# A change to a kernel

A Trainium2 kernel in raw Bass. Each change is traced through the code before it is run; then its result is given, and at the end why.

## The inputs

From the reference program:

~~~python
kernel_name = 'mk_conv_seq_d2_conv_nchw128_r4_8f1e76'
~~~

The reference program's inputs, by name, type and shape:

~~~text
x: float32 [8, 32, 32, 32]
L0_conv_ln1_g: float32 [32]
L0_conv_ln1_b: float32 [32]
L0_conv_scale: float32 [1]
L0_conv_q1: float32 [32, 32, 1, 1]
L0_conv_q3: float32 [32, 32, 3, 3]
L0_conv_k1: float32 [32, 32, 1, 1]
L0_conv_k3: float32 [32, 32, 3, 3]
L0_conv_v1: float32 [32, 32, 1, 1]
L0_conv_v3: float32 [32, 32, 3, 3]
L0_conv_o_w: float32 [32, 32, 1, 1]
L0_conv_ln2_g: float32 [32]
L0_conv_ln2_b: float32 [32]
L0_conv_g1: float32 [64, 32, 1, 1]
L0_conv_g3: float32 [64, 64, 3, 3]
L0_conv_i1: float32 [64, 32, 1, 1]
L0_conv_i3: float32 [64, 64, 3, 3]
L0_conv_r1: float32 [32, 64, 1, 1]
L1_conv_conv1_w: float32 [32, 32, 3, 3]
L1_conv_conv1_b: float32 [32]
L1_conv_conv2_w: float32 [32, 32, 3, 3]
L1_conv_conv2_b: float32 [32]
L1_conv_mask_w: float32 [32, 32, 3, 3]
L1_conv_mask_b: float32 [32]
L1_conv_q_w: float32 [32, 32, 1, 1]
L1_conv_q_b: float32 [32]
L1_conv_k_w: float32 [32, 32, 1, 1]
L1_conv_k_b: float32 [32]
L1_conv_v_w: float32 [32, 32, 1, 1]
L1_conv_v_b: float32 [32]
~~~

## The kernel

This version passes the check below. Parts that the changes do not touch are left out, as marked.

~~~python
from contextlib import ExitStack
import concourse.bass as bass
from concourse import mybir
F32 = mybir.dt.float32
BF16 = mybir.dt.bfloat16
ALU = mybir.AluOpType
ACT = mybir.ActivationFunctionType
AX = mybir.AxisListType
P = 128
B, C, H, W = 8, 32, 32, 32
PAIRS = B // 2
R = P // C
RH = H // R
BLK = RH * W
PW = W + 2
PLANE = (H + 2) * W
D = 4
EC = 64
EPS = 1e-5
SLOPE = 0.2
BANK = 512
TH, TW = 4, 8
KH, KW = TH + 2, TW + 2
KEYS = KH * KW
TA, TB = RH // TH, W // TW
UNITS = 2 * TA * TB
UPB = UNITS // 2
KSLOT = 64
# ... lines 29 to 31 left out
V_BC1, V_BC2, V_BM, V_BQ, V_BK, V_BV, V_SCALE, V_LN, V_OW = 0, 1, 2, 3, 4, 5, 6, 7, 7 + 4 * W
V_END = V_OW + D * C
class Signal:
    def __init__(self, sem, per_pair, start):
        self.sem, self.per_pair, self.start = sem, per_pair, start
    def at(self, pair, k):
        assert k or self.start, self.sem
        return pair * self.per_pair + (k + self.start)
    def before(self, pair):
        return self.at(pair, 0)
    def done(self, pair):
        return self.at(pair, self.per_pair)
def build(nc, x, shape_consts, vectors, w1_qkv, w3_qkv, w1_gi, w3_gi, conv_w, l1_qkv, r1_t, out):
    with ExitStack() as ctx:
        def sb(name, shape, dt=F32):
            return ctx.enter_context(nc.sbuf_tensor(name, shape, dt))
# ... lines 48 to 50 left out
        def signal(name, per_pair, start=0):
            signals.append(Signal(sem(name), per_pair, start))
            return signals[-1]
        ps = ctx.enter_context(nc.psum_tensor("ps", [P, 8, BANK], F32))
        kc = sb("kc", [P, K_END])
        vec = sb("vec", [P, V_END])
# ... lines 57 to 67 left out
        win_bf = sb("win_bf", [P, UPB * KEYS], BF16)
        inv_scale = sb("inv_scale", [P, 1])
# ... lines 70 to 76 stand in the diff
        ln1_out = sb("ln1_out", [P, 2, BLK])
        ln2_out = sb("ln2_out", [P, 2, BLK])
        act_in = sb("act_in", [P, 2, BLK])
        sh_ln1 = sb("sh_ln1", [P, 2, PLANE])
# ... lines 81 to 90 stand in the diff
        sc_d = sb("sc_d", [P, 2 * D])
        sm = sb("sm", [P, 4, 2 * D])
# ... lines 93 to 97 left out
        hn = sb("hn", [P, 2, BLK])
        hc = sb("hc", [P, 2, BLK])
        st6 = sb("st6", [P, 2, 6])
        st = sb("st", [P, 2, 2])
        sts = sb("sts", [P, 8, 2])
        th = sb("th", [P, 2 * BLK])
        msk = sb("msk", [P, 2 * BLK])
        omm = sb("omm", [P, 2 * BLK])
        xm = sb("xm", [P, 2, RH + 2, PW])
        q_bd = sb("q_bd", [P, UNITS, R, TH * TW])
        k_h = sb("k_h", [P, 2, RH + 2, PW])
# ... lines 109 to 114 stand in the diff
        res = sb("res", [P, 2 * BLK])
        dif = sb("dif", [P, 2 * BLK])
# ... lines 117 to 128 stand in the diff
        g_v4_sb = signal("v4_in_sbuf", 1)
        g_gram = signal("gram_in_psum", 1, start=1)
# ... lines 131 to 134 left out
        g_x1 = signal("x1_done", 1)
        g_i = signal("gate_info_in_psum", 4, start=1)
        g_gelu = signal("gelu_done", 4)
        g_gi = signal("gated", 4, start=1)
        g_r1 = signal("r1_in_psum", 1, start=1)
        g_x2 = signal("x2_done", 1, start=1)
        g_xw = signal("key_windows", 2 * TA)
        g_c1 = signal("conv1_in_psum", 1, start=1)
        g_c1_sb = signal("conv1_in_sbuf", 1)
        g_in = signal("inorm_steps", 8)
        g_avg = signal("inorm_averages", 2, start=1)
        g_inr = signal("inorm_rstd", 1)
        g_act = signal("inorm_applied", 2, start=1)
        g_lr = signal("lrelu_done", 1, start=1)
        g_mk = signal("mask_in_psum", 1)
# ... lines 150 to 156 stand in the diff
        g_q_sb = signal("q_in_sbuf", 4)
        g_k_sb = signal("k_in_sbuf", 2)
        g_v_sb = signal("v_in_sbuf", 2)
        g_s = signal("sims_in_psum", 1, start=1)
# ... lines 161 to 170 left out
        x_dram = x.rearrange("b c (r q) w -> r c b (q w)", r=R)
        out_dram = out.rearrange("b c (r q) w -> r c b (q w)", r=R)
        def alone(engine):
            engine.wait_ge(s_zero, Z_PADS)
        def flat(t):
# ... lines 176 to 203 stand in the diff
            sp.dma_start(w1b[:, :], w1_gi).then_inc(s_w, 16)
            sp.dma_start(w3b[:, :, :, :], w3_gi).then_inc(s_w, 16)
            for g in signals:
# ... lines 207 to 263 stand in the diff
        def _(pool):
            for t in (sh_ln1, sh_ln2, sh_x2, sh_in, xm):
                nc.gpsimd.memset(t[:], 0.0).then_inc(s_zero, 1)
# ... lines 267 to 275 stand in the diff
                nc.gpsimd.tensor_tensor(sts[:, 6, :], sts[:, 4, :], neg_half[:, 0:2], ALU.pow)\
                  .then_inc(g_inr.sem, 1)
            def residual(pair):
                pool.wait_ge(g_xm.sem, g_xm.at(pair, 1))
                pool.wait_ge(g_fin.sem, g_fin.before(pair))
# ... lines 281 to 283 left out
                pool.wait_ge(g_x2.sem, g_x2.done(pair))
                nc.gpsimd.tensor_tensor(res[:, :], out1[:, :], flat(x2[:, :, :]), ALU.add)\
# ... lines 286 to 298 stand in the diff
            inorm_rstd(PAIRS - 1)
            residual(PAIRS - 1)
        @block.scalar
        def _(act):
            act.dma_start(kc[:, :], shape_consts).then_inc(s_consts, 16)
            act.wait_ge(s_zero_bd, 3)
            act.dma_start(w_conv[0:3 * C, :, :, :], conv_w).then_inc(s_diag, 16)
            for r in range(R):
# ... lines 307 to 321 stand in the diff
                nc.scalar.activation(qk_t[:, i, :], ps[:, i, :], ACT.Copy).then_inc(g_qkt_sb.sem, 1)
            def v4_evac(pair):
                act.wait_ge(g_v4.sem, g_v4.done(pair))
# ... lines 325 to 330 stand in the diff
            def gelu(pair, n):
                act.wait_ge(g_i.sem, g_i.at(pair, n + 1))
                act.wait_ge(g_gi.sem, g_gi.before(pair))
                nc.scalar.activation(gate[EC:P, n, :], ps[0:EC, GI_BANKS[n], :], ACT.Gelu).then_inc(g_gelu.sem, 1)
            def conv1_evac(pair):
                act.wait_ge(g_c1.sem, g_c1.done(pair))
                act.wait_ge(g_act.sem, g_act.before(pair))
                nc.scalar.activation(hc[:, :, :].rearrange("p i m -> p (i m)"), ps[:, 4, :], ACT.Identity,
                                     bias=vec[:, V_BC1:V_BC1 + 1]).then_inc(g_c1_sb.sem, 1)
            def inorm_apply(pair):
                act.wait_ge(g_in.sem, g_in.done(pair))
                act.wait_ge(g_lr.sem, g_lr.before(pair))
                for i in range(2):
                    nc.scalar.activation(hn[:, i, :], hc[:, i, :], ACT.Identity,
                                         bias=sts[:, 7, i:i + 1], scale=sts[:, 6, i:i + 1])\
                      .then_inc(g_act.sem, 1)
            def tanh_mask(pair):
                act.wait_ge(g_mk.sem, g_mk.done(pair))
                act.wait_ge(g_xm.sem, g_xm.before(pair))
                act.wait_ge(g_res.sem, g_res.before(pair))
                nc.scalar.activation(th[:, :], ps[:, 6, :], ACT.Tanh, bias=half_bm[:, 0:1], scale=0.5)\
                  .then_inc(g_th.sem, 1)
            def out1_evac(pair):
                act.wait_ge(g_c2.sem, g_c2.done(pair))
                act.wait_ge(g_fin.sem, g_fin.before(pair))
                act.wait_ge(g_res.sem, g_res.before(pair))
                nc.scalar.activation(out1[:, :], ps[:, 7, :], ACT.Identity, bias=vec[:, V_BC2:V_BC2 + 1])\
                  .then_inc(g_o1.sem, 1)
# ... lines 359 to 365 stand in the diff
                                         bias=vec[rows, V_BQ:V_BQ + 1]).then_inc(g_q_sb.sem, 1)
            def k_evac(pair):
                act.wait_ge(g_k.sem, g_k.done(pair))
                for i in range(2):
                    nc.scalar.activation(k_h[:, i, :, :].rearrange("p y x -> p (y x)"),
                                         ps[:, 5 + i, 0:(RH + 2) * PW], ACT.Identity,
                                         bias=vec[:, V_BK:V_BK + 1]).then_inc(g_k_sb.sem, 1)
            def key_windows(pair):
                act.wait_ge(g_halo.sem, g_halo.done(pair))
                act.wait_ge(g_v.sem, g_v.before(pair))
                for ia in range(2 * TA):
                    i, a = ia // TA, ia % TA
                    for b in range(TB):
                        ins = nc.scalar.activation(
                            xw[:, TB * ia + b, :].rearrange("p (y x) -> p y x", x=KW),
                            xm[:, i, TH * a:TH * a + KH, TW * b:TW * b + KW], ACT.Copy)
                    ins.then_inc(g_xw.sem, 1)
            def window_exp(pair):
                act.wait_ge(g_sm.sem, g_sm.at(pair, 2))
                nc.scalar.activation(prob[:, :, 0:KEYS], prob[:, :, 0:KEYS], ACT.Exp).then_inc(g_we.sem, 1)
            def probs_t(pair):
                act.wait_ge(g_pv.sem, g_pv.before(pair))
                for t in range(2):
                    act.wait_ge(g_t.sem, g_t.at(pair, t + 1))
                    for h in range(2):
                        rows = slice(KSLOT * h, KSLOT * h + KSLOT)
                        nc.scalar.activation(p_t[rows, 4 * R * t:4 * R * t + 4 * R, h, :],
                                             ps[rows, (7, 4)[t], :].rearrange("p (q m) -> p q m", m=TH * TW),
                                             ACT.Copy).then_inc(g_t_sb.sem, 1)
            act.wait_ge(s_consts, 32)
            act.wait_ge(s_wready, 8)
            def ln1_planes(pair):
                planes("ln1", ln1_out, sh_ln1, g_ln[0], g_v4, pair)
            def ln2_planes(pair):
                planes("ln2", ln2_out, sh_ln2, g_ln[1], g_i, pair)
            def x2_planes(pair):
                planes("x2", x2, sh_x2, g_x2, g_c1, pair)
# ... lines 403 to 444 stand in the diff
            ln1_planes(1)
            with act.Fori(0, PAIRS - 2) as pair:
                step(pair, True)
            step(PAIRS - 2, False)
            last = PAIRS - 1
            conv1_evac(last)
            inorm_apply(last)
            in_planes(last)
            tanh_mask(last)
            out1_evac(last)
            q_evac(last)
            k_evac(last)
            key_windows(last)
            window_exp(last)
            probs_t(last)
        @block.vector
        def _(dve):
# ... lines 462 to 468 left out
            nc.vector.reciprocal(inv_scale[:, :], vec[:, V_SCALE:V_SCALE + 1]).then_inc(s_wready, 1)
# ... lines 470 to 477 left out
              .then_inc(s_wready, 1)
            gi_f = ps[0:3 * C, 1, 0:6 * EC].rearrange("p (m y o) -> p m y o", m=2, o=EC)
# ... lines 480 to 525 stand in the diff
            sm3 = [sm[:, k, :].rearrange("p (i e) -> p i e", e=D) for k in range(3)]
            def per_image(col):
                return sm[:, 3, col:col + 2].unsqueeze(2).broadcast_to([P, 2, D])
            def head_scores(pair):
                g = g_score
                dve.wait_ge(g_gram.sem, g_gram.done(pair))
                eq = kc[:, K_EQ:K_EQ + C].unsqueeze(1).broadcast_to([P, 2 * D, C])
                nc.vector.tensor_tensor(sc_m[:, :, :], ps[:, 3, 0:2 * P].rearrange("p (e c) -> p e c", c=C),
                                        eq, ALU.mult).then_inc(g.sem, 1)
                dve.wait_ge(g.sem, g.at(pair, 1))
                nc.vector.reduce_sum(sc_d[:, :], sc_m[:, :, :], AX.X).then_inc(g.sem, 1)
            def head_max(pair):
                g = g_score
                dve.wait_ge(g_rep.sem, g_rep.done(pair))
                nc.vector.tensor_scalar(sm[:, 0, :], ps[:, 3, 2 * P:2 * P + 2 * D], inv_scale[:, 0:1], None,
                                        ALU.mult).then_inc(g.sem, 1)
                dve.wait_ge(g.sem, g.at(pair, 3))
                nc.vector.reduce_max(sm[:, 3, 0:2], sm3[0], AX.X).then_inc(g.sem, 1)
                dve.wait_ge(g.sem, g.at(pair, 4))
                nc.vector.tensor_tensor(sm3[1], sm3[0], per_image(0), ALU.subtract).then_inc(g.sem, 1)
            def head_mix(pair):
                g = g_score
                dve.wait_ge(g_pexp.sem, g_pexp.done(pair))
                nc.vector.reduce_sum(sm[:, 3, 2:4], sm3[2], AX.X).then_inc(g.sem, 1)
# ... lines 550 to 552 left out
                nc.vector.tensor_tensor(sm3[0], sm3[2], per_image(4), ALU.mult).then_inc(g.sem, 1)
# ... lines 554 to 563 left out
                sel = kc[:, K_SELJ:K_SELJ + R].unsqueeze(2).broadcast_to([P, R, C])
                for i in range(2):
                    mul = nc.vector.tensor_tensor(mix[:, i, :, :], sel,
                                                  mix_s[:, i, :].unsqueeze(1).broadcast_to([P, R, C]), ALU.mult)
# ... lines 568 to 574 stand in the diff
            def ln2_apply(pair):
                ln_apply(1, ln2_out, "ln2", pair)
                planes("ln2", ln2_out, sh_ln2, g_ln[1], g_i, pair)
            def gated(pair, n):
                dve.wait_ge(g_gelu.sem, g_gelu.at(pair, n + 1))
                dve.wait_ge(g_r1.sem, g_r1.before(pair))
                nc.vector.tensor_tensor(gi[EC * (n % 2):EC * (n % 2) + EC, n // 2, :], ps[EC:P, GI_BANKS[n], :],
                                        gate[EC:P, n, :], ALU.mult).then_inc(g_gi.sem, 1)
            def x2_sum(pair):
                dve.wait_ge(g_r1.sem, g_r1.done(pair))
                dve.wait_ge(g_res.sem, g_res.before(pair))
                planes_read("x2", pair)
                nc.vector.tensor_tensor(flat(x2[:, :, :]), ps[:, 1, :], flat(x1[:, :, :]),
                                        ALU.add)\
                  .then_inc(g_x2.sem, 1)
            def inorm(pair):
                g = g_in
                dve.wait_ge(g_c1_sb.sem, g_c1_sb.done(pair))
                dve.wait_ge(g_avg.sem, g_avg.before(pair))
                for i in range(2):
                    ins = nc.vector.bn_stats(st6[:, i, :], hc[:, i, :])
                ins.then_inc(g.sem, 1)
                dve.wait_ge(g.sem, g.at(pair, 1))
                nc.vector.memset(sts[:, 3, :], 0.0)
                for i in range(2):
                    ins = nc.vector.bn_aggr(st[:, i, :], st6[:, i, :])
                ins.then_inc(g.sem, 1)
            def inorm_mean(pair):
                g = g_in
                dve.wait_ge(g_avg.sem, g_avg.at(pair, 1))
                nc.vector.tensor_copy(sts[:, 0, :], ps[:, 5, 0:2]).then_inc(g.sem, 1)
                dve.wait_ge(g.sem, g.at(pair, 3))
                nc.vector.tensor_tensor(sts[:, 1, :], st[:, :, 0], sts[:, 0, :], ALU.subtract).then_inc(g.sem, 1)
                dve.wait_ge(g.sem, g.at(pair, 4))
                for i in range(2):
                    ins = nc.vector.scalar_tensor_tensor(
                        out=sts[:, 2, i:i + 1], in0=sts[:, 1, i:i + 1], scalar=sts[:, 1, i:i + 1],
                        in1=st[:, i, 1:2], op0=ALU.mult, op1=ALU.add)
                ins.then_inc(g.sem, 1)
            def inorm_var(pair):
                g = g_in
                dve.wait_ge(g_avg.sem, g_avg.at(pair, 2))
                nc.vector.tensor_scalar(sts[:, 4, :], ps[:, 5, 2:4], EPS, None, ALU.add).then_inc(g.sem, 1)
                dve.wait_ge(g_inr.sem, g_inr.done(pair))
                for i in range(2):
                    ins = nc.vector.scalar_tensor_tensor(
                        out=sts[:, 7, i:i + 1], in0=sts[:, 0, i:i + 1], scalar=-1.0,
                        in1=sts[:, 6, i:i + 1], op0=ALU.mult, op1=ALU.mult)
                ins.then_inc(g.sem, 2)
            def lrelu(pair):
                dve.wait_ge(g_c2.sem, g_c2.before(pair))
                dve.wait_ge(g_act.sem, g_act.done(pair))
                planes_read("in", pair)
                dve.wait_ge(g_xm.sem, g_xm.before(pair))
                nc.vector.scalar_tensor_tensor(out=flat(act_in[:, :, :]), in0=flat(hn[:, :, :]), scalar=SLOPE,
                                               in1=flat(hn[:, :, :]), op0=ALU.mult, op1=ALU.max)\
                  .then_inc(g_lr.sem, 1)
            def masked(pair):
                dve.wait_ge(g_th.sem, g_th.done(pair))
# ... lines 634 to 643 stand in the diff
                for h in range(2):
                    nc.vector.tensor_copy(v_t[:, 4 * h:4 * h + 4, :].rearrange("p u m -> p (u m)"),
                                          ps[:, (7, 4)[h], :]).then_inc(g_v_sb.sem, 1)
            def window_softmax(pair):
                g = g_sm
                sims = ps[:, 5:7, 0:UPB * KEYS].rearrange("p b (u k) -> p b u k", k=KEYS)
                pr4 = prob[:, :, 0:KEYS].rearrange("p (b u) k -> p b u k", b=2)
                dve.wait_ge(g_s.sem, g_s.done(pair))
                dve.wait_ge(g_t.sem, g_t.before(pair))
                nc.vector.reduce_max(wsm[:, 0, :].rearrange("p (b u) -> p b u", b=2), sims, AX.X)\
                  .then_inc(g.sem, 1)
                dve.wait_ge(g.sem, g.at(pair, 1))
                nc.vector.tensor_tensor(pr4, sims, wsm[:, 0, :].rearrange("p (b u) -> p b u", b=2)
                                        .unsqueeze(3).broadcast_to([P, 2, UPB, KEYS]), ALU.subtract)\
                  .then_inc(g.sem, 1)
            def window_probs(pair):
                g = g_sm
                dve.wait_ge(g_we.sem, g_we.done(pair))
                nc.vector.reduce_sum(wsm[:, 1, :], prob[:, :, 0:KEYS], AX.X).then_inc(g.sem, 1)
                dve.wait_ge(g.sem, g.at(pair, 3))
                nc.vector.reciprocal(wsm[:, 2, :], wsm[:, 1, :]).then_inc(g.sem, 1)
                dve.wait_ge(g.sem, g.at(pair, 4))
                nc.vector.tensor_tensor(prob[:, :, 0:KEYS], prob[:, :, 0:KEYS], wsm[:, 2, :].unsqueeze(2)
                                        .broadcast_to([P, UNITS, KEYS]), ALU.mult)\
                  .then_inc(g.sem, 1)
            def final(pair):
# ... lines 670 to 672 left out
                nc.vector.scalar_tensor_tensor(out=dif[:, :], in0=ps[:, 5, :], scalar=vec[:, V_BV:V_BV + 1],
                                               in1=out1[:, :], op0=ALU.add, op1=ALU.subtract).then_inc(g.sem, 1)
                dve.wait_ge(g.sem, g.at(pair, 1))
                dve.wait_ge(g_res.sem, g_res.done(pair))
                nc.vector.tensor_tensor(dif[:, :], dif[:, :], omm[:, :], ALU.mult).then_inc(g.sem, 1)
                dve.wait_ge(g.sem, g.at(pair, 2))
                dve.wait_ge(g_out.sem, g_out.before(pair))
                nc.vector.tensor_tensor(flat(out_s[:, :, :]), dif[:, :], res[:, :], ALU.add).then_inc(g.sem, 1)
# ... lines 681 to 683 left out
            def lrelu_all(pair):
                lrelu(pair)
                planes("in", act_in, sh_in, g_lr, g_c2, pair)
# ... lines 687 to 714 stand in the diff
            ln_var(0, 0)
            ln1_apply(0)
            head_scores(0)
# ... lines 718 to 733 left out
            last = PAIRS - 1
            inorm(last)
            inorm_mean(last)
# ... lines 737 to 742 stand in the diff
            final(last)
        @block.tensor
        def _(pe):
# ... lines 746 to 763 left out
            pe.wait_ge(s_diag, 16 * (1 + R + 2))
            pe.wait_ge(s_consts, 32)
            def block_conv(planes, bank, weight):
                for dy in range(3):
                    for r in range(R):
                        mm = nc.tensor.matmul(ps[C * r:C * r + C, bank, :], weight(dy),
                                              plane(planes)[:, :, RH * r + dy:RH * r + dy + RH, 0:W],
# ... lines 771 to 777 stand in the diff
                if i == 1:
                    pe.wait_ge(g_x2.sem, g_x2.before(pair))
# ... lines 780 to 797 left out
            def gram(pair):
                for i in range(2):
                    pe.wait_ge(g_qkt_sb.sem, g_qkt_sb.at(pair, i + 1))
                    t = qk_t[:, i, :].rearrange("p (h m k) -> p h m k", h=2, m=2)
                    for h in range(2):
                        mm = nc.tensor.matmul(ps[:, 3, P * i:P * i + P], t[:, h, 1, :], t[:, h, 0, :],
                                              start=(h == 0), stop=(h == 1))
                mm.then_inc(g_gram.sem, 1)
            def by_head(pair):
                pe.wait_ge(g_score.sem, g_score.at(pair, 2))
                nc.tensor.matmul(ps[:, 3, 2 * P:2 * P + 2 * D], kc[:, K_HEAD:K_HEAD + P], sc_d[:, :],
                                 start=True, stop=True).then_inc(g_rep.sem, 1)
            def attn_out(pair):
                pe.wait_ge(g_score.sem, g_score.done(pair))
                pe.wait_ge(g_v4_sb.sem, g_v4_sb.done(pair))
                for i in range(2):
                    mm = nc.tensor.matmul(ps[:, 0, BLK * i:BLK * i + BLK],
                                          mix[:, i, :, :].rearrange("p j o -> p (j o)"), v4[:, i, :],
                                          start=True, stop=True)
                mm.then_inc(g_y.sem, 1)
            def gate_info(pair, i):
                xs = plane(sh_ln2)
                planes_ready("ln2", pair)
                pe.wait_ge(g_x1.sem, g_x1.done(pair))
                for h in range(2):
# ... lines 823 to 827 left out
                    mm.then_inc(g_i.sem, 1)
# ... lines 829 to 834 left out
            def conv1(pair):
                planes_ready("x2", pair)
                pe.wait_ge(g_t_sb.sem, g_t_sb.before(pair))
                block_conv(sh_x2, 4, lambda dy: w_conv[:, 0, dy, :]).then_inc(g_c1.sem, 1)
            def average_mean(pair):
                avg = kc[:, K_AVG:K_AVG + P]
                pe.wait_ge(g_in.sem, g_in.at(pair, 2))
                pe.wait_ge(g_fin.sem, g_fin.before(pair))
                nc.tensor.matmul(ps[:, 5, 0:2], avg, st[:, :, 0], start=True, stop=True).then_inc(g_avg.sem, 1)
            def average_var(pair):
# ... lines 845 to 853 stand in the diff
                for ia in range(2 * TA):
                    i, a = ia // TA, ia % TA
                    rhs = xm[:, i, 1 + TH * a:1 + TH * a + TH, 1:1 + W]\
                        .rearrange("p y (b x) -> p b y x", x=TW)
                    mm = nc.tensor.matmul(ps[:, 4, P * ia:P * ia + P], w_bd[:, 0, :], rhs, start=True, stop=True)
                mm.then_inc(g_q.sem, 1)
            def window_k(pair):
                pe.wait_ge(g_halo.sem, g_halo.done(pair))
                pe.wait_ge(g_in.sem, g_in.at(pair, 6))
# ... lines 863 to 867 left out
            def window_v(pair):
                pe.wait_ge(g_o1.sem, g_o1.done(pair))
                pe.wait_ge(g_q_sb.sem, g_q_sb.done(pair))
                pe.wait_ge(g_xw.sem, g_xw.done(pair))
                for u in range(UNITS):
                    half, t = u % 2, u // 2
                    mm = nc.tensor.matmul(ps[KSLOT * half:KSLOT * half + KEYS, (7, 4)[t // 4],
                                             P * (t % 4):P * (t % 4) + P],
                                          xw[:, u, :], w_bd[:, 2, :], start=True, stop=True)
                mm.then_inc(g_v.sem, 1)
            def window_scores(pair):
                pe.wait_ge(g_k_sb.sem, g_k_sb.done(pair))
                for bank in range(2):
                    nc.tensor.matmul(ps[:, 5 + bank, 0:UPB * KEYS], ident_bf[:, :], win_bf[:, :],
                                     start=True, stop=False, skip_group_check=True)
                for r in range(0, R, 2):
                    rows = slice(C * r, C * r + 2 * C)
# ... lines 885 to 891 left out
                mm.then_inc(g_s.sem, 1)
# ... lines 893 to 912 left out
            def step(pair, more):
                qk(pair + 1, 0)
# ... lines 915 to 930 stand in the diff
                window_out(pair)
# ... lines 932 to 943 left out
            step(PAIRS - 2, False)
            last = PAIRS - 1
# ... lines 946 to 951 stand in the diff
            window_v(last)
            window_scores(last)
            probs_transposed(last)
# ... lines 955 to 1010 left out
~~~

## The check

Each version is built for the chip and then run in the instruction-level simulator with its race detector on. The run must end, and the outputs must be finite and agree with the reference within bounds. A version can fail by a data race, a semaphore race, a deadlock, NaN or inf, wrong values, a read of memory that it has not written, or a refusal by the build. The simulator fills memory that was never written with NaN and refuses most reads of bytes that still belong to an earlier tile.

## Change 1, to the kernel above

~~~diff
--- before.py
+++ after.py
@@ -70,7 +70,8 @@
         half_bm = sb("half_bm", [P, 1])
         ones = sb("ones", [P, 2 * BLK])
         neg_half = sb("neg_half", [P, 2 * RH])
-        x_in = sb("x_in", [P, 2, BLK])
+        x_norm = sb("x_norm", [P, 2, BLK])
+        x_res = sb("x_res", [P, 2, BLK])
         x1 = sb("x1", [P, 2, BLK])
         x2 = sb("x2", [P, 2, BLK])
         out_s = sb("out_s", [P, 2, BLK])
@@ -81,10 +82,8 @@
         sh_ln2 = sb("sh_ln2", [3 * C, 2, PLANE])
         sh_x2 = sb("sh_x2", [P, 2, PLANE])
         sh_in = sb("sh_in", [P, 2, PLANE])
-        ln_c = sb("ln_c", [P, 2 * RH, W])
-        ln_d = sb("ln_d", [P, 2 * RH, W])
-        ln_q = sb("ln_q", [P, 2 * RH, W])
-        ln_s = sb("ln_s", [P, 4, 2 * RH])
+        ln_c, ln_d, ln_q = [[sb(f"{t}_{n}", [P, 2 * RH, W]) for n in (1, 2)] for t in ("ln_c", "ln_d", "ln_q")]
+        ln_s = [sb(f"ln_s_{n}", [P, 4, 2 * RH]) for n in (1, 2)]
         qk_t = sb("qk_t", [P, 2, BANK])
         v4 = sb("v4", [P, 2, BLK])
         sc_m = sb("sc_m", [P, 2 * D, C])
@@ -109,6 +108,7 @@
         xw = sb("xw", [P, UNITS, KEYS])
         v_t = sb("v_t", [P, UNITS // 2, P])
         prob = sb("prob", [P, UNITS, KSLOT])
+        table_in = sb("table_in", [P, 1])
         wsm = sb("wsm", [P, 3, UNITS])
         p_t = sb("p_t", [P, UNITS // 2 * R, 2, TH * TW])
         out1 = sb("out1", [P, 2 * BLK])
@@ -117,12 +117,14 @@
         s_consts, s_w, s_diag = sem("s_consts"), sem("s_w"), sem("s_diag")
         s_zero, s_zero_bd = sem("s_zero"), sem("s_zero_bd")
         s_fold, s_wready = sem("s_fold"), sem("s_wready")
-        g_x = signal("x_loaded", 16 * R)
+        g_xn = signal("x_for_norm_loaded", 16 * R)
+        g_x = signal("x_for_sum_loaded", 16 * R)
         g_ln = [signal("ln1_steps", 7), signal("ln2_steps", 7)]
         g_sq = [signal("ln1_squares", 1), signal("ln2_squares", 1)]
         g_rs = [signal("ln1_rstd", 1), signal("ln2_rstd", 1)]
-        planes_by = {n: [signal(f"{n}_planes_dma", 16 * R, start=1), signal(f"{n}_planes_dve", 1, start=1),
-                         signal(f"{n}_planes_act", 1, start=1)] for n in ("ln1", "ln2", "x2", "in")}
+        planes_by = {n: {e: signal(f"{n}_planes_{e}", 16 * R if e == "dma" else 1, start=1)
+                         for e in (("dma",) if n == "ln1" else ()) + ("dve", "act")}
+                     for n in ("ln1", "ln2", "x2", "in")}
         g_qkt = signal("qkt_in_psum", 2)
         g_qkt_sb = signal("qkt_in_sbuf", 2)
         g_v4 = signal("v4_in_psum", 1, start=1)
@@ -150,7 +152,7 @@
         g_c2 = signal("conv2_in_psum", 1, start=1)
         g_th = signal("tanh_done", 1)
         g_xm = signal("masked_steps", 2, start=1)
-        g_halo = signal("halo_loaded", 2 * 16, start=1)
+        g_halo = signal("halo_copied", 1)
         g_q = signal("q_in_psum", 1)
         g_k = signal("k_in_psum", 1)
         g_v = signal("v_in_psum", 1, start=1)
@@ -176,28 +178,22 @@
             return t.rearrange("p i m -> p (i m)")
         def plane(t):
             return t[:, :, :].rearrange("p i (y x) -> p i y x", x=W)
-        def shift_copies(copy, src, planes, s, last):
+        def shift_copies(copy, src, planes, s, row_blocks):
             cut_left, cut_right = max(1 - s, 0), max(s - 1, 0)
             n = W - cut_left - cut_right
-            for r in range(R):
-                rows = slice(C * r, C * r + C)
+            for r in row_blocks:
                 ins = copy(plane(planes)[C * s:C * s + C, :, 1 + RH * r:1 + RH * r + RH, cut_left:cut_left + n],
-                           src[rows, :, :].rearrange("p i (y x) -> p i y x", x=W)
+                           src[C * r:C * r + C, :, :].rearrange("p i (y x) -> p i y x", x=W)
                            [:, :, :, cut_right:cut_right + n])
-            if last:
-                ins.then_inc(last.sem, 1)
+            return ins
         Z_PADS = 7
         @block.sync
         def _(sp):
-            def load_x(pair):
+            def load(dst, loaded, pair):
                 for r in range(R):
-                    sp.dma_start(x_in[C * r:C * r + C, :, :],
-                                 x_dram[r][:, bass.ts(pair, 2), :]).then_inc(g_x.sem, 16)
-            def spread(src, planes, done):
-                for r in range(R):
-                    start = (1 + RH * r) * W
-                    sp.dma_start(planes[C:2 * C, :, start:start + BLK], src[C * r:C * r + C]).then_inc(done.sem, 16)
-            load_x(0)
+                    sp.dma_start(dst[C * r:C * r + C, :, :],
+                                 x_dram[r][:, bass.ts(pair, 2), :]).then_inc(loaded.sem, 16)
+            load(x_norm, g_xn, 0)
             sp.dma_start(vec[:, :], vectors).then_inc(s_consts, 16)
             sp.dma_start(w1a[:, :], w1_qkv).then_inc(s_w, 16)
             sp.dma_start(w3a[:, :, :, :], w3_qkv).then_inc(s_w, 16)
@@ -207,57 +203,41 @@
                 if g.start:
                     sp.sem_inc(g.sem, g.start)
             sp.wait_ge(s_zero, Z_PADS)
+            load(x_res, g_x, 0)
             def ln1_planes(pair):
                 sp.wait_ge(g_v4.sem, g_v4.before(pair))
                 sp.wait_ge(g_ln[0].sem, g_ln[0].done(pair))
-                spread(ln1_out, sh_ln1, planes_by["ln1"][0])
-            def ln2_planes(pair):
-                sp.wait_ge(g_ln[1].sem, g_ln[1].done(pair))
-                sp.wait_ge(g_i.sem, g_i.before(pair))
-                spread(ln2_out, sh_ln2, planes_by["ln2"][0])
-            def x2_planes(pair):
-                sp.wait_ge(g_x2.sem, g_x2.done(pair))
-                alone(sp)
-                sp.wait_ge(g_c1.sem, g_c1.before(pair))
-                spread(x2, sh_x2, planes_by["x2"][0])
-            def in_planes(pair):
-                alone(sp)
-                sp.wait_ge(g_lr.sem, g_lr.done(pair))
-                spread(act_in, sh_in, planes_by["in"][0])
-            def halo(pair):
-                sp.wait_ge(g_xm.sem, g_xm.at(pair, 2))
-                sp.dma_start(xm[C:P, :, 0, :], xm[0:P - C, :, RH, :]).then_inc(g_halo.sem, 16)
-                sp.dma_start(xm[0:P - C, :, RH + 1, :], xm[C:P, :, 1, :]).then_inc(g_halo.sem, 16)
+                for r in range(R):
+                    start = (1 + RH * r) * W
+                    sp.dma_start(sh_ln1[C:2 * C, :, start:start + BLK], ln1_out[C * r:C * r + C])\
+                      .then_inc(planes_by["ln1"]["dma"].sem, 16)
             def store(pair):
                 alone(sp)
                 sp.wait_ge(g_fin.sem, g_fin.done(pair))
                 for r in range(R):
                     sp.dma_start(out_dram[r][:, bass.ts(pair, 2), :], out_s[C * r:C * r + C, :, :])\
                       .then_inc(g_out.sem, 16)
-            def load_next(pair):
+            def load_norm(pair):
                 alone(sp)
-                sp.wait_ge(g_x1.sem, g_x1.done(pair))
-                load_x(pair + 1)
+                sp.wait_ge(g_ln[0].sem, g_ln[0].at(pair - 1, 2))
+                load(x_norm, g_xn, pair)
+            def load_res(pair):
+                alone(sp)
+                sp.wait_ge(g_x1.sem, g_x1.done(pair - 1))
+                load(x_res, g_x, pair)
             def step(pair, more):
-                in_planes(pair)
                 if more:
-                    load_next(pair + 1)
-                ln2_planes(pair + 1)
-                halo(pair)
-                x2_planes(pair + 1)
-                if more:
+                    load_norm(pair + 2)
                     ln1_planes(pair + 2)
+                    load_res(pair + 2)
                 store(pair)
             ln1_planes(0)
-            load_next(0)
-            ln2_planes(0)
-            x2_planes(0)
+            load_norm(1)
+            load_res(1)
             ln1_planes(1)
             with sp.Fori(0, PAIRS - 2) as pair:
                 step(pair, True)
             step(PAIRS - 2, False)
-            in_planes(PAIRS - 1)
-            halo(PAIRS - 1)
             store(PAIRS - 1)
             sp.wait_ge(g_out.sem, g_out.done(PAIRS - 1))
         @block.gpsimd
@@ -267,9 +247,10 @@
             nc.gpsimd.memset(neg_half[:, :], -0.5).then_inc(s_zero, 1)
             nc.gpsimd.memset(ones[:, :], 1.0).then_inc(s_zero, 1)
             pool.wait_ge(s_zero, Z_PADS)
-            def rstd(g, rs, pair):
+            def rstd(n, pair):
+                g, rs = g_ln[n], g_rs[n]
                 pool.wait_ge(g.sem, g.at(pair, 5))
-                nc.gpsimd.tensor_tensor(ln_s[:, 3, :], ln_s[:, 2, :], neg_half[:, :], ALU.pow)\
+                nc.gpsimd.tensor_tensor(ln_s[n][:, 3, :], ln_s[n][:, 2, :], neg_half[:, :], ALU.pow)\
                   .then_inc(rs.sem, 1)
             def inorm_rstd(pair):
                 pool.wait_ge(g_in.sem, g_in.at(pair, 6))
@@ -286,13 +267,13 @@
                   .then_inc(g_res.sem, 1)
             def step(pair, more):
                 inorm_rstd(pair)
-                rstd(g_ln[1], g_rs[1], pair + 1)
+                if more:
+                    rstd(0, pair + 2)
+                rstd(1, pair + 1)
                 residual(pair)
-                if more:
-                    rstd(g_ln[0], g_rs[0], pair + 2)
-            rstd(g_ln[0], g_rs[0], 0)
-            rstd(g_ln[1], g_rs[1], 0)
-            rstd(g_ln[0], g_rs[0], 1)
+            rstd(0, 0)
+            rstd(1, 0)
+            rstd(0, 1)
             with pool.Fori(0, PAIRS - 2) as pair:
                 step(pair, True)
             step(PAIRS - 2, False)
@@ -307,15 +288,18 @@
                 act.dma_start(w_bd[C * r:C * r + C, :, C * r:C * r + C], l1_qkv).then_inc(s_diag, 16)
             for h in range(2):
                 act.dma_start(w_r1[EC * h:EC * h + EC, h, :], r1_t).then_inc(s_diag, 16)
-            def squares(g, sq, pair):
+            def squares(n, pair):
+                g, sq = g_ln[n], g_sq[n]
                 act.wait_ge(g.sem, g.at(pair, 2))
-                nc.scalar.activation(ln_q[:, :, :], ln_c[:, :, :], ACT.Square).then_inc(sq.sem, 1)
+                nc.scalar.activation(ln_q[n][:, :, :], ln_c[n][:, :, :], ACT.Square).then_inc(sq.sem, 1)
             def act_copy(o, i):
                 return nc.scalar.activation(o, i, ACT.Copy)
             def planes(name, src, dst, src_ready, reader, pair):
                 act.wait_ge(src_ready.sem, src_ready.done(pair))
                 act.wait_ge(reader.sem, reader.before(pair))
-                shift_copies(act_copy, src, dst, 2, planes_by[name][2])
+                if name != "ln1":
+                    shift_copies(act_copy, src, dst, 1, (R - 1,))
+                shift_copies(act_copy, src, dst, 2, range(R)).then_inc(planes_by[name]["act"].sem, 1)
             def qk_t_evac(pair, i):
                 act.wait_ge(g_qkt.sem, g_qkt.at(pair, i + 1))
                 act.wait_ge(g_gram.sem, g_gram.before(pair))
@@ -325,6 +309,8 @@
                 act.wait_ge(g_y.sem, g_y.before(pair))
                 nc.scalar.activation(v4[:, :, :].rearrange("p i m -> p (i m)"), ps[:, 2, :], ACT.Copy)\
                   .then_inc(g_v4_sb.sem, 1)
+            def load_exp_table():
+                nc.scalar.activation(table_in[:, :], vec[:, V_SCALE:V_SCALE + 1], ACT.Exp)
             def head_exp(pair):
                 act.wait_ge(g_score.sem, g_score.at(pair, 5))
                 nc.scalar.activation(sm[:, 2, :], sm[:, 1, :], ACT.Exp).then_inc(g_pexp.sem, 1)
@@ -359,7 +345,7 @@
             def q_evac(pair):
                 act.wait_ge(g_q.sem, g_q.done(pair))
                 act.wait_ge(g_s.sem, g_s.before(pair))
-                for r in range(R):
+                for r in range(R // 2):
                     rows = slice(C * r, C * r + C)
                     nc.scalar.activation(q_bd[rows, :, r, :],
                                          ps[rows, 4, :].rearrange("p (u m) -> p u m", u=UNITS), ACT.Identity,
@@ -403,42 +389,43 @@
             def in_planes(pair):
                 planes("in", act_in, sh_in, g_lr, g_c2, pair)
             def step(pair, more):
+                load_exp_table()
+                qk_t_evac(pair + 1, 0)
                 conv1_evac(pair)
-                qk_t_evac(pair + 1, 0)
                 qk_t_evac(pair + 1, 1)
+                head_exp(pair + 1)
                 inorm_apply(pair)
+                v4_evac(pair + 1)
                 in_planes(pair)
-                v4_evac(pair + 1)
-                head_exp(pair + 1)
+                if more:
+                    squares(0, pair + 2)
                 tanh_mask(pair)
+                q_evac(pair)
+                squares(1, pair + 1)
+                k_evac(pair)
                 out1_evac(pair)
-                q_evac(pair)
-                squares(g_ln[1], g_sq[1], pair + 1)
-                k_evac(pair)
                 key_windows(pair)
                 ln2_planes(pair + 1)
                 window_exp(pair)
                 gelu(pair + 1, 0)
                 gelu(pair + 1, 1)
+                probs_t(pair)
                 if more:
-                    squares(g_ln[0], g_sq[0], pair + 2)
-                probs_t(pair)
+                    ln1_planes(pair + 2)
                 gelu(pair + 1, 2)
                 gelu(pair + 1, 3)
-                if more:
-                    ln1_planes(pair + 2)
                 x2_planes(pair + 1)
-            squares(g_ln[0], g_sq[0], 0)
+            squares(0, 0)
             ln1_planes(0)
             qk_t_evac(0, 0)
             qk_t_evac(0, 1)
             v4_evac(0)
             head_exp(0)
-            squares(g_ln[1], g_sq[1], 0)
+            squares(1, 0)
             ln2_planes(0)
             gelu(0, 0)
             gelu(0, 1)
-            squares(g_ln[0], g_sq[0], 1)
+            squares(0, 1)
             gelu(0, 2)
             gelu(0, 3)
             x2_planes(0)
@@ -480,46 +467,49 @@
             nc.vector.tensor_copy(w_gi[:, :, :, :].rearrange("p y m o -> p m y o"), gi_f).then_inc(s_wready, 1)
             dve.wait_ge(s_wready, 8)
             dve.wait_ge(s_zero, Z_PADS)
-            def ln_per_row(k):
-                return ln_s[:, k, :].unsqueeze(2).broadcast_to([P, 2 * RH, W])
+            def ln_per_row(n, k):
+                return ln_s[n][:, k, :].unsqueeze(2).broadcast_to([P, 2 * RH, W])
             def ln_per_col(k):
                 return vec[:, V_LN + W * k:V_LN + W * k + W].unsqueeze(1).broadcast_to([P, 2 * RH, W])
             def ln_center(n, src, pair):
                 g = g_ln[n]
                 x3 = src.rearrange("p i (y x) -> p (i y) x", x=W)
-                nc.vector.reduce_sum(ln_s[:, 0, :], x3, AX.X).then_inc(g.sem, 1)
+                nc.vector.reduce_sum(ln_s[n][:, 0, :], x3, AX.X).then_inc(g.sem, 1)
                 dve.wait_ge(g.sem, g.at(pair, 1))
-                nc.vector.scalar_tensor_tensor(out=ln_c[:, :, :], in0=ln_per_row(0), scalar=1.0 / W, in1=x3,
+                nc.vector.scalar_tensor_tensor(out=ln_c[n][:, :, :], in0=ln_per_row(n, 0), scalar=1.0 / W, in1=x3,
                                                op0=ALU.mult, op1=ALU.subtract).then_inc(g.sem, 1)
                 dve.wait_ge(g.sem, g.at(pair, 2))
-                nc.vector.tensor_tensor(ln_d[:, :, :], ln_c[:, :, :], ln_per_col(2 * n), ALU.mult).then_inc(g.sem, 1)
+                nc.vector.tensor_tensor(ln_d[n][:, :, :], ln_c[n][:, :, :], ln_per_col(2 * n), ALU.mult).then_inc(g.sem, 1)
             def ln_var(n, pair):
                 g, sq = g_ln[n], g_sq[n]
                 dve.wait_ge(sq.sem, sq.done(pair))
-                nc.vector.reduce_sum(ln_s[:, 1, :], ln_q[:, :, :], AX.X).then_inc(g.sem, 1)
+                nc.vector.reduce_sum(ln_s[n][:, 1, :], ln_q[n][:, :, :], AX.X).then_inc(g.sem, 1)
                 dve.wait_ge(g.sem, g.at(pair, 4))
-                nc.vector.tensor_scalar(ln_s[:, 2, :], ln_s[:, 1, :], 1.0 / W, EPS, ALU.mult, ALU.add)\
+                nc.vector.tensor_scalar(ln_s[n][:, 2, :], ln_s[n][:, 1, :], 1.0 / W, EPS, ALU.mult, ALU.add)\
                   .then_inc(g.sem, 1)
             def ln_apply(n, dst, name, pair):
                 g, rs = g_ln[n], g_rs[n]
                 dve.wait_ge(rs.sem, rs.done(pair))
-                nc.vector.tensor_tensor(ln_d[:, :, :], ln_d[:, :, :], ln_per_row(3), ALU.mult).then_inc(g.sem, 1)
+                nc.vector.tensor_tensor(ln_d[n][:, :, :], ln_d[n][:, :, :], ln_per_row(n, 3), ALU.mult).then_inc(g.sem, 1)
                 dve.wait_ge(g.sem, g.at(pair, 6))
                 planes_read(name, pair)
                 nc.vector.tensor_tensor(dst[:, :, :].rearrange("p i (y x) -> p (i y) x", x=W),
-                                        ln_per_col(2 * n + 1), ln_d[:, :, :], ALU.subtract).then_inc(g.sem, 1)
+                                        ln_per_col(2 * n + 1), ln_d[n][:, :, :], ALU.subtract).then_inc(g.sem, 1)
             def planes_read(name, pair):
-                for g in (planes_by[name][0], planes_by[name][2]):
-                    dve.wait_ge(g.sem, g.before(pair))
+                for engine, g in planes_by[name].items():
+                    if engine != "dve":
+                        dve.wait_ge(g.sem, g.before(pair))
             def planes(name, src, dst, src_ready, reader, pair):
                 dve.wait_ge(src_ready.sem, src_ready.done(pair))
                 dve.wait_ge(reader.sem, reader.before(pair))
                 if name == "ln1":
-                    shift_copies(nc.vector.tensor_copy, src, dst, 3, None)
-                shift_copies(nc.vector.tensor_copy, src, dst, 0, planes_by[name][1])
+                    shift_copies(nc.vector.tensor_copy, src, dst, 3, range(R))
+                else:
+                    shift_copies(nc.vector.tensor_copy, src, dst, 1, range(R - 1))
+                shift_copies(nc.vector.tensor_copy, src, dst, 0, range(R)).then_inc(planes_by[name]["dve"].sem, 1)
             def ln1_center(pair):
-                dve.wait_ge(g_x.sem, g_x.done(pair))
-                ln_center(0, x_in[:, :, :], pair)
+                dve.wait_ge(g_xn.sem, g_xn.done(pair))
+                ln_center(0, x_norm[:, :, :], pair)
             def ln1_apply(pair):
                 ln_apply(0, ln1_out, "ln1", pair)
                 planes("ln1", ln1_out, sh_ln1, g_ln[0], g_v4, pair)
@@ -568,7 +558,8 @@
                 mul.then_inc(g.sem, 1)
             def ln2_center(pair):
                 dve.wait_ge(g_y.sem, g_y.done(pair))
-                nc.vector.tensor_tensor(flat(x1[:, :, :]), ps[:, 0, :], flat(x_in[:, :, :]), ALU.add)\
+                dve.wait_ge(g_x.sem, g_x.done(pair))
+                nc.vector.tensor_tensor(flat(x1[:, :, :]), ps[:, 0, :], flat(x_res[:, :, :]), ALU.add)\
                   .then_inc(g_x1.sem, 1)
                 dve.wait_ge(g_x1.sem, g_x1.done(pair))
                 ln_center(1, x1[:, :, :], pair)
@@ -634,10 +625,23 @@
                 nc.vector.tensor_scalar(msk[:, :], th[:, :], 0.5, 0.5, ALU.mult, ALU.add).then_inc(g_xm.sem, 1)
                 dve.wait_ge(g_xm.sem, g_xm.at(pair, 1))
                 dve.wait_ge(g_v.sem, g_v.before(pair))
-                dve.wait_ge(g_halo.sem, g_halo.before(pair))
                 nc.vector.tensor_tensor(xm[:, :, 1:1 + RH, 1:1 + W],
                                         msk[:, :].rearrange("p (i y x) -> p i y x", i=2, x=W),
                                         act_in[:, :, :].rearrange("p i (y x) -> p i y x", x=W), ALU.mult).then_inc(g_xm.sem, 1)
+                dve.wait_ge(g_xm.sem, g_xm.at(pair, 2))
+                for r in range(R - 1):
+                    nc.vector.tensor_copy(xm[C * r + C:C * r + 2 * C, :, 0, :], xm[C * r:C * r + C, :, RH, :])
+                    ins = nc.vector.tensor_copy(xm[C * r:C * r + C, :, RH + 1, :],
+                                                xm[C * r + C:C * r + 2 * C, :, 1, :])
+                ins.then_inc(g_halo.sem, 1)
+            def q_evac(pair):
+                dve.wait_ge(g_q.sem, g_q.done(pair))
+                dve.wait_ge(g_s.sem, g_s.before(pair))
+                for r in range(R // 2, R):
+                    rows = slice(C * r, C * r + C)
+                    nc.vector.tensor_scalar(q_bd[rows, :, r, :],
+                                            ps[rows, 4, :].rearrange("p (u m) -> p u m", u=UNITS),
+                                            vec[rows, V_BQ:V_BQ + 1], None, ALU.add).then_inc(g_q_sb.sem, 1)
             def v_evac(pair):
                 dve.wait_ge(g_v.sem, g_v.done(pair))
                 dve.wait_ge(g_pv.sem, g_pv.before(pair))
@@ -687,28 +691,29 @@
             def step(pair, more):
                 inorm(pair)
                 inorm_mean(pair)
+                head_scores(pair + 1)
                 inorm_var(pair)
+                head_max(pair + 1)
                 lrelu_all(pair)
-                head_scores(pair + 1)
-                head_max(pair + 1)
                 head_mix(pair + 1)
+                if more:
+                    ln1_center(pair + 2)
+                masked(pair)
                 ln2_center(pair + 1)
-                masked(pair)
+                q_evac(pair)
+                if more:
+                    ln_var(0, pair + 2)
                 ln_var(1, pair + 1)
                 ln2_apply(pair + 1)
+                window_softmax(pair)
                 v_evac(pair)
-                window_softmax(pair)
+                window_probs(pair)
                 if more:
-                    ln1_center(pair + 2)
-                window_probs(pair)
+                    ln1_apply(pair + 2)
                 gated(pair + 1, 0)
                 gated(pair + 1, 1)
-                if more:
-                    ln_var(0, pair + 2)
                 gated(pair + 1, 2)
                 gated(pair + 1, 3)
-                if more:
-                    ln1_apply(pair + 2)
                 x2_all(pair + 1)
                 final(pair)
             ln1_center(0)
@@ -737,6 +742,7 @@
             inorm_var(last)
             lrelu_all(last)
             masked(last)
+            q_evac(last)
             v_evac(last)
             window_softmax(last)
             window_probs(last)
@@ -771,7 +777,7 @@
                                               start=(dy == 0), stop=(dy == 2))
                 return mm
             def planes_ready(name, pair):
-                for g in planes_by[name]:
+                for g in planes_by[name].values():
                     pe.wait_ge(g.sem, g.done(pair))
             def qk(pair, i):
                 planes_ready("ln1", pair)
@@ -845,9 +851,10 @@
                 avg = kc[:, K_AVG:K_AVG + P]
                 pe.wait_ge(g_in.sem, g_in.at(pair, 5))
                 nc.tensor.matmul(ps[:, 5, 2:4], avg, sts[:, 2, :], start=True, stop=True).then_inc(g_avg.sem, 1)
-            def conv2(pair):
+            def mask_conv(pair):
                 planes_ready("in", pair)
                 block_conv(sh_in, 6, lambda dy: w_conv[:, 2, dy, :]).then_inc(g_mk.sem, 1)
+            def conv2(pair):
                 block_conv(sh_in, 7, lambda dy: w_conv[:, 1, dy, :]).then_inc(g_c2.sem, 1)
             def window_q(pair):
                 pe.wait_ge(g_xm.sem, g_xm.done(pair))
@@ -915,16 +922,17 @@
                 conv1(pair)
                 qk(pair + 1, 1)
                 average_mean(pair)
+                gram(pair + 1)
+                average_var(pair)
+                by_head(pair + 1)
                 v_by_head(pair + 1)
-                average_var(pair)
-                gram(pair + 1)
-                by_head(pair + 1)
+                mask_conv(pair)
+                attn_out(pair + 1)
                 conv2(pair)
-                attn_out(pair + 1)
                 window_q(pair)
                 window_k(pair)
+                window_scores(pair)
                 window_v(pair)
-                window_scores(pair)
                 gate_info(pair + 1, 0)
                 probs_transposed(pair)
                 gate_info(pair + 1, 1)
@@ -946,6 +954,7 @@
             conv1(last)
             average_mean(last)
             average_var(last)
+            mask_conv(last)
             conv2(last)
             window_q(last)
             window_k(last)
~~~

### Trace

1. The diff, in order.
   - `x_in` becomes `x_norm` and `x_res`. `ln_c`, `ln_d`, `ln_q` and `ln_s` are doubled. `table_in` is new.
   - `g_x` splits into `g_xn` and `g_x`. `planes_by` becomes a dict with a DMA member for ln1 only. `g_halo` becomes one step with no start.
   - `shift_copies` takes row blocks and returns its last instruction.
   - SP loses the ln2, x2, in and halo DMAs and gains `load_norm` and `load_res`.
   - Pool moves `rstd(0, pair + 2)` earlier.
   - ACT copies plane 1 for block R-1, adds `load_exp_table`, evacuates q for r=0,1 only, and is reordered.
   - DVE copies plane 1 for blocks 0..2, makes the halo, evacuates q for r=2,3, and is reordered.
   - PE splits `conv2` into `mask_conv` (bank 6) and `conv2` (bank 7), moves `gram` up, and runs `window_scores` before `window_v` in `step`.

2. Loads. Can `load_norm(m)` overwrite `x_norm` in use? It waits `g_ln[0].at(pair - 1, 2)`. Both readers, the sum and the centring, are steps 1 and 2 of `ln_center`. `load_res` waits `g_x1.done(pair - 1)`, after the only read of `x_res`. Each `g_xn` round is 4×16=64, and the next starts only after DVE has passed `g_xn.done`, so rounds do not mix. Pair 0 loads `x_norm` first and `x_res` after the pads, and `ln2_center` waits `g_x.done`. Closed.

3. Planes. With s=1, both cuts are 0 and n=32, so rows C:2C receive the full width that the DMA gave. DVE covers r=0..2 and ACT r=3. Each engine increments its own signal once, after its last copy, and PE waits on all members. Sources are protected by `planes_read`, which waits for ACT and, for ln1, the DMA. Destinations are protected by `reader.before(pair)`. Closed.

4. Halo. `masked` waits `g_xm.at(pair, 2)`, then copies row RH of block r to row 0 of block r+1 and row 1 of block r+1 to row RH+1 of block r. These are 32-partition single-input copies starting at 32-multiples, and read and written rows are disjoint. Could `key_windows` of the previous pair still read the halo? DVE waited `g_v.before(pair)`, and `window_v` waits `g_xw.done`, so those reads ended. `window_k` precedes `window_v` on PE. No printed line calls `g_halo.before`, so the lost start trips no printed assert.

5. LayerNorm buffers. `ln1_center(pair+2)` now runs before `ln2_apply(pair+1)` completes, and the two norms hold separate copies. Pool takes `rstd(0, m)` after DVE's `ln_var(0, m)` and `rstd(1, n)` after `ln_var(1, n)`, in DVE's order. Closed.

6. Deadlock trip with pair=0, n=1, m=2.
   - PE `qk(1,0)`, `conv1(0)`, `qk(1,1)` feed ACT's `qk_t_evac`, `conv1_evac`, `qk_t_evac` in that order.
   - DVE `inorm` to step 2 releases `average_mean`. `gram(1)` releases `head_scores`. `inorm_mean` had reached step 5, so `average_var` runs, and `by_head` gets score 2.
   - Pool rstd gets step 6. `head_max`, `head_exp`, `inorm_apply`, `lrelu_all`, `head_mix` follow.
   - `ln1_center(2)` needs SP's `load_norm(2)`, which waits only on pair 1 step 2, from the prologue.
   - `mask_conv`, `tanh_mask`, `masked`, `attn_out`, `ln2_center`, `conv2`, `window_q` proceed. ACT's `squares(1,1)` needs `ln2_center(1)`, already before DVE's `q_evac`.
   - The middle trips repeat this. The last trip drops m everywhere, and the epilogue lists `q_evac` on both engines. No cycle is visible.

7. Split q evacuation. ACT reads bank 4 on partitions 0–63 and DVE on 64–127 at possibly the same time. The Trainium skill's PSUM page states that different quadrants of one bank may be accessed together. DVE may read PSUM, write SBUF, and use the `[32,1]` scalar. `g_q_sb` still receives 2+2=4, and `window_v` waits `done`, so bank 4 is not overwritten early. Old readers of `q_bd` are excluded by `g_s.before(pair)`.

8. Who orders the new DVE writes of `q_bd[64:128]` before `window_scores` reads them? Formerly PE ran `window_v`, with `pe.wait_ge(g_q_sb.sem, g_q_sb.done(pair))`, before `window_scores`. ACT also did all q blocks before `k_evac`, so `g_k_sb.done` followed them in ACT's FIFO.
   - Now `step` has `window_k(pair)`, `window_scores(pair)`, `window_v(pair)`. The printed wait of `window_scores` is only `pe.wait_ge(g_k_sb.sem, g_k_sb.done(pair))`.
   - That covers ACT's r=0,1, since `q_evac` precedes `k_evac` there. It says nothing of DVE's r=2,3.

9. Is there a transitive path? Between ACT's `q_evac` and `k_evac` stands `squares(1, pair + 1)`, waiting for `ln2_center` step 2. DVE issues that before `q_evac`, so it proves nothing about `q_evac`. `window_k` waits `g_halo` and `g_in`, both earlier on DVE. The first printed PE wait reached after DVE's q evacuation is inside `window_v`, now too late. For pair 0 PE can thus pass at `g_k_sb`=2 while `g_q_sb` is 2 or 3. The r=2 matmuls use `rows` 64:128, exactly DVE's share.

10. The loop body of `window_scores` (lines 885–891) and part of `window_k` are left out. A wait on `g_q_sb` there would close step 8. No printed line shows one. The epilogue keeps `window_v(last)` first, so only the pairs run through `step` are exposed.

11. Remaining places. DVE's `window_softmax` reads banks 5 and 6 while `window_v` writes 7 and 4: disjoint. `conv2` has no wait of its own but follows `mask_conv` on PE. `table_in` has no reader. `gram` moved ahead of `v_by_head` uses bank 3, not 2.

12. Weighing. Buffers, loads, planes and halo close, and no cycle was found. The one open access is PE's read of `q_bd[64:128]` in `window_scores`. The removed order came from `window_v`'s `g_q_sb` wait and from ACT's FIFO, and the printed lines put nothing in its place. A race detector goes by ordering, so a lucky schedule would not help. The forecast is a data race on `q_bd`, with the unseen loop body as the main reason for doubt.

Verdict before the run: it fails with a data race (chance of passing: 42 in 100).

### Result

The version failed with a data race.

~~~text
RaceCondition: Single-core race (core 0)
READ(q_bd) without proper synchronization with prior op WRITE(q_bd) which is DVE instruction #134, but this READ is only synchronized with DVE instructions through #132.
Prior Instruction I-987 : DVE TensorScalarPtr wait:S[sims_in_psum]>=R[DVE_tmp_840] out=[dt.float32@q_bd_set+131136:[[2048, 32], [128, 16], [1, 32]]] in=[dt.float32@ps_set+264192:[[4096, 32], [1, 512]], dt.float32@vec_set+16835:[[263, 32], [1, 1]]] op0=AluOpType.add reverse0=False op1=AluOpType.bypass reverse1=False apply_transpose=False is_tensor_scalar_addr=False is_scalar_tensor_tensor=False is_tensor_tensor_scan=False negate_second_output=False  update:S[q_in_sbuf]++1
Current Instruction I-1633 :  PE Matmult out=[dt.float32@ps_set+264704:[[4096, 64], [1, 60]]] in=[dt.float32@k_h_set:[[680, 128], [34, 6], [1, 10]], dt.float32@q_bd_set+64:[[2048, 128], [1, 64]]] start_tensor_calc=False stop_tensor_calc=False tile_size=(128, 64) tile_position=(0, 64) 
~~~

## Trying a fix

Steps 8 and 9 found it: I-987, DVE #134, writes `q_bd` from partition 64 (131136 = 64·2048 + 64, r=2); PE's I-1633 reads all 128 partitions with DVE covered through #132. `window_scores` itself must wait for all four `g_q_sb` increments, wherever it is called.

~~~diff
--- before.py
+++ after.py
@@ -884,4 +884,5 @@
                 mm.then_inc(g_v.sem, 1)
             def window_scores(pair):
+                pe.wait_ge(g_q_sb.sem, g_q_sb.done(pair))
                 pe.wait_ge(g_k_sb.sem, g_k_sb.done(pair))
                 for bank in range(2):
~~~

The count 4·(pair + 1) needs two increments from ACT and two from DVE, so both shares of `q_bd` precede the scores. Neither `q_evac` waits for this pair's scores: they need `g_q` and `g_s.before(pair)`, so no cycle arises. No count or space changes. The swap of scores and `window_v` could still hide a second fault in left-out lines, but the printed bank uses are ordered. Chance of passing: 88 in 100.

The patched version passed the check.

The run confirms the patch, in the simulator only: no chip ran it. The added wait cures the fault, since `window_scores` now follows both engines' shares of `q_bd`. It gives up the possible overlap of the scores with DVE's `q_evac`; the early `window_scores` and the split evacuation both stay. The try's "must wait", "wherever it is called" is too strict: a wait earlier on PE would also do, and in the epilogue `window_v(last)` already awaits the same count before `window_scores(last)`. The printed code shows no other open access. That left-out lines hide no second fault was a guess, which the pass supports.

## Why change 1 failed

The rule is from the Trainium skill's page "Trainium Architecture — The Big Picture": engines run in parallel and synchronize only through semaphores. `g_k_sb`, raised by ACT alone, orders only ACT's share. Before the change ACT wrote all q blocks ahead of `k_evac`, and `window_v`, which awaits `g_q_sb`, preceded `window_scores`. A chip could read stale queries and give wrong scores (not run).

The trace in hindsight. Step 8 decided it, and step 9 ruled out the transitive path.

Step 9 is false in "The r=2 matmuls use `rows` 64:128, exactly DVE's share" if that is read as the `q_bd` operand: that operand spans 128 partitions and columns 64 to 127. The 64 partitions from 64 are those of the output.

Steps 9 and 10 leaned on left-out lines; the failure settles that no wait there orders the pair. Step 6 on deadlock also used the unseen prologue. The failing run did not settle it; the patched version, which ends, bears it out.

To carry over. When an evacuation is split between two engines, or its consumer is moved ahead of the instruction that waited for it, check that the consumer is still ordered after both writers, by its own wait, by an earlier wait on its engine, or through another engine that waited. A FIFO path through one engine covers the other's share only if that engine has waited for it.
